# A change to a kernel

A Trainium2 kernel in Tile for eight cores. Each change is traced through the code before it is run; then its result is given, and at the end why.

## The inputs

From the reference program:

~~~python
kernel_name = 'mk_adaln_d1_jaxref_r4_a2eb44'
~~~

The reference program's inputs, by name, type and shape, before any split over the cores:

~~~text
L0_attn_x: bfloat16 [8, 1024, 256]
L0_attn_wq: bfloat16 [256, 256]
L0_attn_aq: bfloat16 [16, 256]
L0_attn_bq: bfloat16 [256, 16]
L0_attn_wk: bfloat16 [256, 256]
L0_attn_ak: bfloat16 [16, 256]
L0_attn_bk: bfloat16 [256, 16]
L0_attn_wv: bfloat16 [256, 256]
L0_attn_av: bfloat16 [16, 256]
L0_attn_bv: bfloat16 [256, 16]
L0_attn_wo: bfloat16 [256, 256]
L0_attn_ao: bfloat16 [16, 256]
L0_attn_bo: bfloat16 [256, 16]
L0_ffn_Wg: bfloat16 [4, 256]
L0_ffn_bg: bfloat16 [4]
L0_ffn_Wi: bfloat16 [1024, 256]
L0_ffn_Wo: bfloat16 [256, 1024]
L0_ffn_A: bfloat16 [4, 4, 256]
L0_ffn_B: bfloat16 [4, 1024, 4]
L0_c: bfloat16 [8, 256]
L0_wmod: bfloat16 [256, 1536]
~~~

## The kernel

This version passes the check below.

~~~python
import concourse.bass as bass
from concourse import mybir
BF = mybir.dt.bfloat16
F32 = mybir.dt.float32
ALU = mybir.AluOpType
AF = mybir.ActivationFunctionType
AX = mybir.AxisListType
PSUM = bass.MemoryType.PSUM
CW = 256
ORDER = (1, 2, 0, 3)
FIN = [(2, 3), (4, 5), (0, 1), (6,), (7,)]
SHIFT = 24.0
HIGH = 100.0
LOW = 46.0
LAG = 2
SLACK = 0.3
def input_shard_spec():
    b = ("core_a", "core_b", "hbm")
    return {"L0_attn_x": (b, None, None), "L0_c": (b, None)}
def kernel(tc, ins, outs):
    nc = tc.nc
    out = outs[0]
    x = ins["L0_attn_x"]
    ctxs = []
    def pool(*a, **k):
        p = tc.tile_pool(*a, **k)
        ctxs.append(p)
        return p.__enter__()
    cst = pool(name="cst", bufs=1)
    big = pool(name="big", bufs=1)
    wk_ = pool(name="work", bufs=2)
    pp = pool(name="pp", bufs=20)
    ps_c = pool(name="ps_c", bufs=1, space=PSUM)
    ps_a = pool(name="ps_a", bufs=7, space=PSUM)
    pe_cols = [0]
    def width(o):
        n = 1
        for d in o.shape[1:]:
            n *= d
        return n
    now = [0.0]
    free = {}
    step_end = [0.0]
    RATE = {"dve": (0.08, 1.05e-3), "pool": (0.15, 2.5e-3), "act": (0.06, 0.85e-3)}
    class Eng:
        def __init__(self, eng, key):
            self.eng, self.key = eng, key
        def __getattr__(self, name):
            f = getattr(self.eng, name)
            def call(*a, **k):
                o = a[0] if a else k["out"]
                n = width(a[1]) if name in ("tensor_reduce", "bn_stats") else width(o)
                b, r = RATE[self.key]
                i = a[1] if len(a) > 1 else k.get("in_")
                if self.key == "dve" and name in ("tensor_copy", "tensor_scalar") and o.dtype == BF and i.dtype == BF:
                    r *= 0.55
                free[self.key] = max(free.get(self.key, 0.0), now[0]) + b + r * n
                step_end[0] = max(step_end[0], free[self.key])
                return f(*a, **k)
            return call
    VE, GE, AE = Eng(nc.vector, "dve"), Eng(nc.gpsimd, "pool"), Eng(nc.scalar, "act")
    def mm(o, **k):
        pe_cols[0] += width(o)
        return nc.tensor.matmul(o, **k)
    def tr(o, i, idn):
        pe_cols[0] += width(o)
        return nc.tensor.transpose(o, i, idn)
    xs = big.tile([128, 8, 256], BF, name="xs")
    def ldx(a, b):
        nc.sync.dma_start(out=xs[:, a:b, :], in_=x[:, a * 128:b * 128].rearrange("o (t p) d -> p (o t) d", p=128))
    c2 = cst.tile([2, 128], BF, name="c2")
    wmod = big.tile([128, 2, 1536], BF, name="wmod")
    wsrc = ins["L0_wmod"].rearrange("(k p) n -> p k n", p=128)
    wraw = {n: big.tile([128, 2, 256], BF, name="w" + n) for n in "qkvo"}
    Aall = cst.tile([128, 256], BF, name="Aall")
    Ball = cst.tile([128, 2, 4, 32], BF, name="Ball")
    warm = cst.tile([1, 8], F32, name="warm")
    ones = cst.tile([128, 512], BF, name="ones")
    ident = cst.tile([128, 128], BF, name="ident")
    zer = cst.tile([128, 240], BF, name="zer")
    VE.memset(zer[:], 0.0)
    VE.memset(Ball[:], 0.0)
    VE.memset(warm[:], 0.0)
    VE.memset(ones[:], 1.0)
    VE.memset(Aall[:], 0.0)
    nc.gpsimd.affine_select(out=ident[:], in_=ones[:, 0:128], compare_op=ALU.is_equal, fill=0.0, base=0,
                            pattern=[[-1, 128]], channel_multiplier=1)
    def lda(n, eng):
        i = "qkvo".index(n)
        eng.dma_start(out=Aall[32 * i:32 * i + 16, :], in_=ins["L0_attn_a" + n][:, :])
    def ldb(n, eng):
        i = "qkvo".index(n)
        eng.dma_start(out=Ball[:, :, i, 0:16], in_=ins["L0_attn_b" + n].rearrange("(t p) r -> p t r", p=128))
    def ldw(n):
        nc.sync.dma_start(out=wraw[n][:], in_=ins["L0_attn_w" + n].rearrange("(t p) d -> p t d", p=128))
    ldx(2, 4)
    nc.sync.dma_start(out=c2[:], in_=ins["L0_c"].rearrange("o (k p) -> (o k) p", k=2))
    ldb("q", nc.scalar)
    ldb("k", nc.scalar)
    AE.activation(warm[:], warm[:], AF.Exp)
    ldb("v", nc.scalar)
    ldb("o", nc.scalar)
    nc.sync.dma_start(out=wmod[:, :, 0:512], in_=wsrc[:, :, 0:512])
    ldw("q")
    lda("q", nc.sync)
    ldw("k")
    lda("k", nc.sync)
    ldx(0, 2)
    ldw("v")
    lda("v", nc.sync)
    ldx(4, 8)
    lda("o", nc.sync)
    ldw("o")
    nc.sync.dma_start(out=wmod[:, :, 512:1536], in_=wsrc[:, :, 512:1536])
    WiS = big.tile([128, 8, 256], BF, name="WiS")
    nc.sync.dma_start(out=WiS[:], in_=ins["L0_ffn_Wi"].rearrange("(p j) d -> p j d", j=8))
    WoS = big.tile([128, 2, 1024], BF, name="WoS")
    nc.sync.dma_start(out=WoS[:], in_=ins["L0_ffn_Wo"].rearrange("(t p) f -> p t f", p=128))
    GA = cst.tile([128, 256], BF, name="GA")
    nc.gpsimd.memset(GA[:], 0.0)
    nc.sync.dma_start(out=GA[0:4, :], in_=ins["L0_ffn_Wg"][:, :])
    nc.sync.dma_start(out=GA[4:20, :], in_=ins["L0_ffn_A"].rearrange("e r d -> (e r) d"))
    Bf = cst.tile([128, 4, 8, 4], BF, name="Bf")
    nc.sync.dma_start(out=Bf[:], in_=ins["L0_ffn_B"].rearrange("e (p j) r -> p e j r", j=8))
    bgb = cst.tile([128, 4], BF, name="bgb")
    nc.sync.dma_start(out=bgb[:], in_=ins["L0_ffn_bg"][:].partition_broadcast(128))
    pj = cst.tile([128, 4], F32, name="pj")
    pmask = cst.tile([128, 2], F32, name="pmask")
    nc.gpsimd.memset(pj[:], 1.0)
    nc.gpsimd.affine_select(out=pj[:], in_=pj[:], pattern=[[-32, 4]], compare_op=ALU.is_ge, fill=0.0, base=0,
                            channel_multiplier=1)
    nc.gpsimd.affine_select(out=pj[:], in_=pj[:], pattern=[[32, 4]], compare_op=ALU.is_ge, fill=0.0, base=15,
                            channel_multiplier=-1)
    VE.tensor_reduce(pmask[:, 0:1], pj[:], AX.X, ALU.add)
    VE.tensor_scalar(pmask[:, 1:2], pmask[:, 0:1], -1.0, 1.0, ALU.mult, ALU.add)
    inj = cst.tile([128, 2], F32, name="inj")
    ij = cst.tile([128, 2, 4], F32, name="ij")
    nc.gpsimd.memset(ij[:], 1.0)
    nc.gpsimd.affine_select(out=ij[:], in_=ij[:], pattern=[[16, 2], [-32, 4]], compare_op=ALU.is_equal, fill=0.0, base=-16,
                            channel_multiplier=1)
    VE.tensor_reduce(inj[:], ij[:], AX.X, ALU.add)
    injq = cst.tile([128, 2], F32, name="injq")
    VE.tensor_scalar(injq[:], inj[:], -4.0 * SHIFT, None, ALU.mult)
    notinj = cst.tile([128, 2], F32, name="notinj")
    VE.tensor_scalar(notinj[:], inj[:], -1.0, 1.0, ALU.mult, ALU.add)
    bo = cst.tile([128, 2, 16], BF, name="bo")
    nc.gpsimd.memset(bo[:], 1.0)
    nc.gpsimd.affine_select(out=bo[:], in_=bo[:], pattern=[[128, 2], [-16, 16]], compare_op=ALU.is_ge, fill=0.0, base=0,
                            channel_multiplier=1)
    nc.gpsimd.affine_select(out=bo[:], in_=bo[:], pattern=[[-128, 2], [16, 16]], compare_op=ALU.is_ge, fill=0.0, base=15,
                            channel_multiplier=-1)
    neg = cst.tile([128, 128], BF, name="neg")
    nc.gpsimd.memset(neg[:], -1e30)
    nc.gpsimd.affine_select(out=neg[:], in_=neg[:], pattern=[[1, 128]], compare_op=ALU.is_ge, fill=0.0, base=-1,
                            channel_multiplier=-1)
    negT = cst.tile([128, 128], BF, name="negT")
    nc.gpsimd.memset(negT[:], -1e30)
    nc.gpsimd.affine_select(out=negT[:], in_=negT[:], pattern=[[-1, 128]], compare_op=ALU.is_ge, fill=0.0, base=-1,
                            channel_multiplier=1)
    mn = cst.tile([128, 2, 2, 128], BF, name="mn")
    nc.gpsimd.memset(mn[:], 0.0)
    thr = cst.tile([128, 4, 4], F32, name="thr")
    VE.memset(thr[:], 1.2e-38)
    for e in range(1, 4):
        VE.memset(thr[:, e, 0:e], 0.0)
    mhalf = cst.tile([128, 2], F32, name="mhalf")
    VE.memset(mhalf[:], -0.5)
    Vc = [big.tile([128, 2, 16, 17], BF, name=f"V{c}") for c in range(4)]
    lo_t = [cst.tile([128, len(f), 128], BF, name=f"lo{i}") for i, f in enumerate(FIN)]
    Bp2 = [cst.tile([128, 8, 128], BF, name=f"Bp2{i}") for i in range(2)]
    sT = cst.tile([128, 2, 2], BF, name="sT")
    def mk_silu():
        th = cst.tile([2, 128], F32, name="th")
        AE.activation(th[:], c2[:], AF.Tanh, scale=0.5)
        sl = cst.tile([2, 128], F32, name="sl")
        VE.scalar_tensor_tensor(sl[:], th[:], 1.0, c2[:], ALU.add, ALU.mult)
        sl2 = cst.tile([2, 2, 128], BF, name="sl2")
        VE.tensor_scalar(sl2[:, 0, :], sl[:], 0.5, None, ALU.mult)
        VE.scalar_tensor_tensor(sl2[:, 1, :], sl[:], 0.5, sl2[:, 0, :], ALU.mult, ALU.subtract)
        sT_ps = ps_a.tile([128, 4], BF, name="sT_ps", tag="a")
        for hl in range(2):
            tr(sT_ps[:, 2 * hl:2 * hl + 2], sl2[:, hl, :], ident[0:2, 0:2])
        VE.tensor_copy(sT[:], sT_ps[:].rearrange("p (a b) -> p a b", a=2))
    modc = cst.tile([128, 8], F32, name="modc")
    def mod_cols(first, col0):
        ps = ps_a.tile([128, 4], F32, name="modps", tag="a")
        for jj in range(2):
            for dt in range(2):
                for k in range(2):
                    for hl in range(2):
                        mm(ps[:, 2 * jj + dt:2 * jj + dt + 1],
                                         lhsT=wmod[:, k, (first + jj) * 256 + dt * 128:(first + jj) * 256 + dt * 128 + 128],
                                         rhs=sT[:, hl, k:k + 1], start=(k + hl == 0), stop=(k + hl == 2))
        VE.tensor_copy(modc[:, col0:col0 + 2], ps[:, 0:2])
        VE.tensor_scalar(modc[:, col0 + 2:col0 + 4], ps[:, 2:4], 1.0, None, ALU.add)
    hT = big.tile([128, 2, 1024], BF, name="hT")
    h2T = big.tile([128, 2, 1024], BF, name="h2T")
    x2 = big.tile([128, 8, 256], F32, name="x2")
    def ln_stats(src, ts):
        n = len(ts)
        mv = wk_.tile([128, 2, 2], F32, name="mv", bufs=4)
        for i, t in enumerate(ts):
            st = wk_.tile([128, 6], F32, name="st", bufs=4)
            VE.bn_stats(st[:], src[:, t, :])
            VE.bn_aggr(mv[:, i, :], st[:])
        ve = wk_.tile([128, 2], F32, name="ve", bufs=4)
        GE.tensor_scalar(ve[:, 0:n], mv[:, 0:n, 1], 1.0, 1e-5, ALU.mult, ALU.add)
        rs = wk_.tile([128, 2], F32, name="rs", bufs=4)
        GE.tensor_tensor(rs[:, 0:n], ve[:, 0:n], mhalf[:, 0:n], ALU.pow)
        return mv, rs
    def ln_norm(src, ts, mv, rs):
        xn = wk_.tile([128, 2, 256], BF, name="xn", bufs=4)
        for i, t in enumerate(ts):
            VE.tensor_scalar(xn[:, i, :], src[:, t, :], mv[:, i, 0:1], rs[:, i:i + 1], ALU.subtract, ALU.mult)
        return xn
    def ln_tr(xn, ts, dst, mcol, act=False):
        n = len(ts)
        if act:
            pst = [ps_a.tile([128, 256], BF, name="lnps", tag="a") for _ in range(2)]
        else:
            ps = ps_a.tile([128, 2, 256], BF, name="lnps", tag="a")
            pst = [ps[:, dt] for dt in range(2)]
        for dt in range(2):
            for i in range(n):
                tr(pst[dt][:, i * 128:(i + 1) * 128], xn[:, i, dt * 128:(dt + 1) * 128], ident[:])
        for dt in range(2):
            sc, bi = modc[:, mcol + 2 + dt:mcol + 3 + dt], modc[:, mcol + dt:mcol + dt + 1]
            o = dst[:, dt, ts[0] * 128:(ts[-1] + 1) * 128]
            if act and dt == 1:
                AE.activation(o, pst[dt][:, 0:128 * n], AF.Identity, scale=sc, bias=bi)
            else:
                VE.tensor_scalar(o, pst[dt][:, 0:128 * n], sc, bi, ALU.mult, ALU.add)
    Bt = cst.tile([128, 256], BF, name="Bt")
    WT = {}
    def mk_bt(lo, hi):
        bt_ps = ps_a.tile([128, 256], BF, name="bt_ps", tag="a")
        for ot in range(2):
            tr(bt_ps[lo:hi, ot * 128:(ot + 1) * 128],
                                Ball[:, ot, lo // 32:hi // 32].rearrange("p a b -> p (a b)"), ident[:])
        AE.mul(Bt[lo:hi], bt_ps[lo:hi], 1.0 / 16.0)
    def mkw(n):
        i = "qkvo".index(n)
        ps = ps_a.tile([128, 2, 256], F32, name="wps", tag="a")
        for dt in range(2):
            for ot in range(2):
                mm(ps[:, dt, ot * 128:(ot + 1) * 128], lhsT=wraw[n][:, ot, dt * 128:(dt + 1) * 128],
                                 rhs=ident[:], start=(dt + ot == 0), stop=False)
        for dt in range(2):
            mm(ps[:, dt, :], lhsT=Aall[32 * i:32 * i + 16, dt * 128:(dt + 1) * 128],
                             rhs=Bt[32 * i:32 * i + 16, :], start=False, stop=(dt == 1))
        WT[n] = big.tile([128, 2, 256], BF, name="WT" + n)
        return ps
    kX01 = [big.tile([128, 2, 512], BF, name=f"kX01{i}") for i in range(2)]
    kXc = {c: [big.tile([128, 2, 256], BF, name=f"kX{c}{i}") for i in range(2)] for c in (2, 3)}
    qXc = [[big.tile([128, 2, 256], BF, name=f"qX{c}{i}") for i in range(2)] for c in range(4)]
    def kx(par, kb):
        if kb < 4:
            return kX01[par][:, :, kb * 128:(kb + 1) * 128]
        return kXc[kb // 2][par][:, :, (kb % 2) * 128:(kb % 2 + 1) * 128]
    def qx(par, t):
        return qXc[t // 2][par][:, :, (t % 2) * 128:(t % 2 + 1) * 128]
    def proj_mm(p, n, mt, cols):
        for k in range(2):
            mm(p, lhsT=WT[n][:, k, mt * 128:(mt + 1) * 128], rhs=hT[:, k, cols], start=(k == 0), stop=(k == 1))
    def proj_v(c, act=False):
        p = ps_a.tile([128, 2, 256], F32, name="vp", tag="a")
        for mt in range(2):
            for k in range(2):
                mm(p[:, mt, :], lhsT=hT[:, k, c * CW + mt * 128:c * CW + (mt + 1) * 128],
                   rhs=WT["v"][:, k, :], start=(k == 0), stop=(k == 1))
        o, i = Vc[c][:, :, :, 0:16], p[:].rearrange("p t (h d) -> p t h d", d=16)
        if act:
            AE.copy(o, i)
        else:
            VE.tensor_copy(o, i)
    def split(dst, src, ic, eng):
        for par in range(2):
            eng.tensor_scalar(dst[par][:], src[:], pmask[:, par:par + 1], ic[:, par:par + 1], ALU.mult, ALU.add)
    def proj_f(n, c):
        p = ps_a.tile([128, 2, 256], F32, name=n + "p", tag="a")
        for mt in range(2):
            proj_mm(p[:, mt, :], n, mt, slice(c * CW, (c + 1) * CW))
        f = wk_.tile([128, 2, 256], BF, name=n + "f")
        VE.tensor_copy(f[:], p[:])
        return f
    def g_exact(t):
        mx = wk_.tile([128, 4, 4], F32, name="mx")
        for kb in [t] + list(range(t)):
            for jp in (0, 2):
                ps = [ps_a.tile([128, 4, 128], F32, name="Sn", tag="a") for _ in range(2)]
                if kb == t:
                    for p in ps:
                        mm(p[:], lhsT=ident[:], rhs=neg[:].unsqueeze(1).to_broadcast([128, 4, 128]), start=True, stop=False,
                           skip_group_check=True)
                for mt in range(2):
                    for par in range(2):
                        for j in (jp, jp + 1):
                            r = slice(32 * j, 32 * j + 32)
                            nc.tensor.matmul(ps[j - jp][:, 2 * mt + par, :], lhsT=qx(par, t)[r, mt, :],
                                             rhs=kx(par, kb)[r, mt, :], start=(kb != t), stop=True, skip_group_check=True)
                for j in (jp, jp + 1):
                    if kb == t:
                        VE.tensor_reduce(mx[:, j, :], ps[j - jp][:], AX.X, ALU.max)
                    else:
                        m2 = wk_.tile([128, 4], F32, name="m2")
                        VE.tensor_reduce(m2[:], ps[j - jp][:], AX.X, ALU.max)
                        VE.tensor_tensor(mx[:, j, :], mx[:, j, :], m2[:], ALU.max)
                yield
        set_nat(mx)
        yield
        set_rows(t, ps_a.tile([128, 2, 2, 128], BF, name="mnT", tag="a"))
        yield
    def set_nat(mx):
        for par in range(2):
            o = mn[:, par].rearrange("p m (j r) -> p m j r", r=32)[:, :, :, 16 * (1 - par)]
            VE.tensor_scalar(o, mx[:].rearrange("p j (m r) -> p m j r", r=2)[:, :, :, par], 4.0 * SHIFT, -1.0,
                                    ALU.add, ALU.mult)
    def set_rows(t, ps):
        for par in range(2):
            for mt in range(2):
                tr(ps[:, par, mt, :], mn[:, par, mt, :], ident[:])
        for par in range(2):
            VE.scalar_tensor_tensor(qx(par, t), qx(par, t), notinj[:, par:par + 1], ps[:, par], ALU.mult, ALU.add)
    def exact_fallback(t, banks, trb):
        mx = wk_.tile([128, 4, 4], F32, name="mx")
        n = (t + 1) * 128
        for j in range(4):
            r = slice(32 * j, 32 * j + 32)
            for i in range(4):
                mt, par = divmod(i, 2)
                for b, k0 in enumerate(range(0, n, 512)):
                    ps, k1 = banks[b], min(n, k0 + 512)
                    for s0, tl in ((0, kX01), (512, kXc[2]), (768, kXc[3])):
                        a, e = max(k0, s0), min(k1, s0 + tl[0].shape[2])
                        if a < e:
                            nc.tensor.matmul(ps[:, a - k0:e - k0], lhsT=qx(par, t)[r, mt, :], rhs=tl[par][r, mt, a - s0:e - s0],
                                             start=True, stop=(e < n), skip_group_check=True)
                    if k1 == n:
                        nc.tensor.matmul(ps[:, n - 128 - k0:n - k0], lhsT=ident[:], rhs=neg[:], start=False, stop=True,
                                         skip_group_check=True)
                    if b == 0:
                        VE.tensor_reduce(mx[:, j, i:i + 1], ps[:, 0:k1 - k0], AX.X, ALU.max)
                    else:
                        m2 = wk_.tile([128, 4], F32, name="m2")
                        VE.tensor_reduce(m2[:, 0:1], ps[:, 0:k1 - k0], AX.X, ALU.max)
                        VE.tensor_tensor(mx[:, j, i:i + 1], mx[:, j, i:i + 1], m2[:, 0:1], ALU.max)
        set_nat(mx)
        set_rows(t, trb)
    kmx = cst.tile([16, 1], F32, name="kmx")
    kbs = cst.tile([16, 1], F32, name="kbs")
    flg = {c: cst.tile([1, 1], mybir.dt.int32, name=f"flg{c}") for c in (1, 2, 3)}
    def flag(c, qm):
        kc = wk_.tile([16, 1], F32, name="kc")
        VE.scalar_tensor_tensor(kc[:], kmx[:], 1.0 / (16.0 * HIGH * HIGH), kbs[:], ALU.mult, ALU.max)
        vi = wk_.tile([16, 1], BF, name="vi")
        VE.tensor_scalar(vi[:], qm, kc[:], 1.0, ALU.mult, ALU.is_ge)
        return vi
    def flag_mm(c, vi):
        ps = ps_a.tile([1, 1], F32, name="vps", tag="a")
        mm(ps[:], lhsT=vi[:], rhs=ones[0:16, 0:1], start=True, stop=True)
        VE.tensor_copy(flg[c][:], ps[:])
    flag_reg = {}
    def guard(t):
        c = t // 2
        if c not in flag_reg:
            flag_reg[c] = nc.values_load(flg[c][0:1, 0:1], min_val=0, max_val=16)
        banks = [ps_a.tile([128, 512], F32, name="Sn", tag="a") for _ in range(1 if t < 4 else 2)]
        trb = ps_a.tile([128, 2, 2, 128], BF, name="mnT", tag="a")
        kept = dict(free), pe_cols[0]
        with tc.If(flag_reg[c] > 0):
            exact_fallback(t, banks, trb)
        free.update(kept[0])
        pe_cols[0] = kept[1]
    def g_proj(c):
        ts = (2 * c, 2 * c + 1)
        mv, rs = ln_stats(xs, ts)
        yield
        yield
        xn = ln_norm(xs, ts, mv, rs)
        yield
        ln_tr(xn, ts, hT, 0)
        yield
        kf = proj_f("k", c)
        sk = wk_.tile([128, 2, 256], BF, name="sk")
        GE.tensor_tensor(sk[:], kf[:], kf[:], ALU.mult)
        yield
        split(kXc[c], kf, inj, VE)
        qf = proj_f("q", c)
        sq = wk_.tile([128, 2, 256], BF, name="sq")
        GE.tensor_tensor(sq[:], qf[:], qf[:], ALU.mult)
        yield
        split(qXc[c], qf, injq, VE if c == 2 else GE)
        proj_v(c)
        yield
        ps = ps_a.tile([16, 2, 256], F32, name="nps", tag="a")
        for i, f in enumerate((sk, sq)):
            for mt in range(2):
                mm(ps[:, i, :], lhsT=bo[:, mt, :], rhs=f[:, mt, :], start=(mt == 0), stop=(mt == 1))
        nm = wk_.tile([16, 2], F32, name="nm")
        VE.tensor_reduce(nm[:], ps[:], AX.X, ALU.max)
        VE.tensor_tensor(kmx[:], kmx[:], nm[:, 0:1], ALU.max)
        vi = flag(c, nm[:, 1:2])
        yield
        yield
        flag_mm(c, vi)
        done.add(c)
        yield
    quads = []
    for c in ORDER:
        for t in (2 * c, 2 * c + 1):
            order = [t] + list(range(t))
            for n, kb in enumerate(order):
                quads.append((t, kb, n == 0, n == len(order) - 1))
    Sx, Px, cns, cxs = {}, {}, {}, [None]
    def q_scores(u):
        t, kb, first, last = quads[u]
        Sx[u] = [ps_a.tile([128, 2, 2, 128], F32, name="S", tag="a") for _ in range(4)]
        for jp in (0, 2):
            for mt in range(2):
                for par in range(2):
                    for j in (jp, jp + 1):
                        r = slice(32 * j, 32 * j + 32)
                        nc.tensor.matmul(Sx[u][j][:, mt, par, :], lhsT=kx(par, kb)[r, mt, :],
                                         rhs=qx(par, t)[r, mt, :], start=(kb != t or mt + par == 0), stop=(kb != t),
                                         skip_group_check=True)
        if kb == t:
            for j in range(4):
                mm(Sx[u][j][:].rearrange("p m r q -> p (m r) q"), lhsT=ident[:],
                   rhs=negT[:].unsqueeze(1).to_broadcast([128, 4, 128]), start=False, stop=True, skip_group_check=True)
    def q_exp(u):
        t, kb, first, last = quads[u]
        S = Sx.pop(u)
        Px[u] = []
        for j in range(4):
            P = pp.tile([128, 4, 128], BF, name="P")
            Px[u].append(P)
            AE.activation(P[:], S[j][:].rearrange("p m r q -> p (m r) q"), AF.Exp, scale=0.25)
    def q_pv(u):
        t, kb, first, last = quads[u]
        Ps = Px.pop(u)
        if first:
            cxs[0] = ps_c.tile([128, 512], F32, name="cx")
        cx = cxs[0][:, 0:272].rearrange("p (j m r e) -> p j m r e", j=4, m=2, r=2)
        for j in range(4):
            for m in range(2):
                for par in range(2):
                    i = 2 * m + par
                    nc.tensor.matmul(cx[:, j, m, par, :], lhsT=Ps[j][:, i, :], rhs=Vc[kb // 2][:, kb % 2, 8 * m + 2 * j + par, :],
                                     start=(first and j + i == 0), stop=(last and j + i == 6), skip_group_check=True)
        if last:
            rc = wk_.tile([128, 4, 2, 2], F32, name="rc")
            VE.reciprocal(rc[:], cx[:, :, :, :, 16])
            cn = cns[t] = wk_.tile([128, 2, 4, 2, 16], BF, name="cn", bufs=8)
            for m in range(2):
                VE.tensor_tensor(cn[:, m], cx[:, :, m, :, 0:16],
                                        rc[:, :, m].unsqueeze(3).to_broadcast([128, 4, 2, 16]), ALU.mult)
            for i, f in enumerate(FIN):
                if f[-1] == t:
                    add(g_finish(i), 10 + i)
    gsb = cst.tile([128, 2, 256], F32, name="gsb")
    WiT = big.tile([128, 2, 8, 128], BF, name="WiT")
    WoT = big.tile([128, 8, 256], BF, name="WoT")
    GAT = cst.tile([128, 2, 20], BF, name="GAT")
    BT = [big.tile([128, 8, 128], BF, name=f"BT{i}") for i in range(2)]
    flock = []
    half = [0]
    done = set()
    srep = cst.tile([128, 2, 2, 128], BF, name="srep")
    graw = cst.tile([128, 512], F32, name="graw")
    gm = cst.tile([128, 512], F32, name="gm")
    sg = cst.tile([128, 512], F32, name="sg")
    def gate_mm():
        for i, j in enumerate((2, 5)):
            gp = ps_a.tile([128, 256], F32, name="gp", tag="a")
            for k in range(2):
                for hl in range(2):
                    mm(gp[:], lhsT=srep[:, hl, k, :], rhs=wmod[:, k, j * 256:(j + 1) * 256],
                       start=(k + hl == 0), stop=(k + hl == 2))
            AE.copy(graw[:, i * 256:(i + 1) * 256], gp[:])
    def gates():
        ga_ = gsb[:].rearrange("p a b -> p (a b)")
        GE.tensor_scalar(gm[:], graw[:], 0.25, None, ALU.max)
        GE.tensor_scalar(sg[:], graw[:], 0.0, None, ALU.is_ge)
        yield
        GE.tensor_scalar(ga_, graw[:], -0.25, None, ALU.min)
        GE.tensor_tensor(gm[:], gm[:], ga_, ALU.subtract)
        yield
        GE.tensor_tensor(gm[:], gm[:], sg[:], ALU.mult)
        GE.tensor_tensor(ga_, ga_, gm[:], ALU.add)
        yield
    def g_prep():
        mod_cols(3, 4)
        while 2 not in done:
            yield
        yield from gates()
        while free["pool"] > now[0] + 3:
            yield
        ps = mkw("o")
        VE.tensor_tensor(WT["o"][:], ps[:], gsb[:, 0:1, :].to_broadcast([128, 2, 256]), ALU.mult)
        done.add("out")
        yield
        for k in range(2):
            ps = ps_a.tile([128, 8, 128], BF, name="wips", tag="a")
            for j in range(8):
                tr(ps[:, j, :], WiS[:, j, k * 128:(k + 1) * 128], ident[:])
            VE.tensor_copy(WiT[:, k], ps[:])
            yield
        ps = ps_a.tile([128, 2, 128], BF, name="gaps", tag="a")
        for k in range(2):
            tr(ps[:, k, :], GA[:, k * 128:(k + 1) * 128], ident[:])
        VE.tensor_copy(GAT[:], ps[:, :, 0:20])
        Bs = Bf[:].rearrange("p e j r -> p j e r")
        v4 = lambda i, o0: Bp2[i][:, :, o0:o0 + 16].rearrange("p j (e r) -> p j e r", r=4)
        GE.tensor_copy(v4(0, 0), Bs)
        GE.tensor_copy(v4(1, 16), Bs)
        GE.tensor_scalar(v4(1, 0), Bs, -1.0, None, ALU.mult)
        yield
        for jh in range(2):
            ps = ps_a.tile([128, 4, 256], BF, name="wops", tag="a")
            for j in range(4):
                for t in range(2):
                    src = WoS[:, t, :].rearrange("p (q j) -> p j q", j=8)[:, jh * 4 + j, :]
                    tr(ps[:, j, t * 128:(t + 1) * 128], src, ident[:])
            VE.tensor_tensor(WoT[:, jh * 4:(jh + 1) * 4, :], ps[:], gsb[:, 1:2, :].to_broadcast([128, 4, 256]), ALU.mult)
            yield
        for i in range(2):
            ps = ps_a.tile([128, 8, 128], BF, name="btps", tag="a")
            for j in range(8):
                tr(ps[:, j, :], Bp2[i][:, j, :], ident[:])
            VE.tensor_copy(BT[i][:], ps[:])
            yield
        done.add("ffn")
    every = [big.tile([128, 8, 256 * len(f)], BF, name=f"ev{i}") for i, f in enumerate(FIN)]
    obs = [big.tile([128, len(f), 256], BF, name=f"ob{i}") for i, f in enumerate(FIN)]
    def dummy(n, w=512):
        d = ps_a.tile([128, 512], F32, name="warmup", tag="a")
        for _ in range(n):
            mm(d[:, 0:w], lhsT=ones[:, 0:128], rhs=ones[:, 0:w], start=True, stop=True)
    def g_finish(fi):
        ts = FIN[fi]
        n = len(ts)
        W = 128 * n
        tsl = slice(ts[0], ts[-1] + 1)
        hs = slice(ts[0] * 128, (ts[-1] + 1) * 128)
        tail = fi == len(FIN) - 1
        yield
        if not tail:
            yield
        while "out" not in done:
            yield
        cT = wk_.tile([128, 2, 256], BF, name="cT")
        ps2 = ps_a.tile([128, 2, 2, 128], BF, name="cps2", tag="a")
        for i, t in enumerate(ts):
            for k in range(2):
                tr(ps2[:, k, i, :], cns[t][:, k].rearrange("p j r d -> p (j r d)"), ident[:])
        VE.tensor_copy(cT[:, :, 0:W], ps2[:, :, 0:n].rearrange("p k t q -> p k (t q)"))
        if tail:
            dummy(2)
        yield
        op = ps_a.tile([128, 2, 256], F32, name="op", tag="a")
        for i in range(n):
            for k in range(2):
                mm(op[:, i, :], lhsT=cT[:, k, i * 128:(i + 1) * 128], rhs=WT["o"][:, k, :],
                                 start=(k == 0), stop=(k == 1))
        VE.tensor_tensor(x2[:, tsl, :], op[:, 0:n], xs[:, tsl, :], ALU.add)
        if tail:
            dummy(12)
        yield
        mv, rs = ln_stats(x2, ts)
        yield
        if not tail:
            yield
        xn = ln_norm(x2, ts, mv, rs)
        yield
        ln_tr(xn, ts, h2T, 4, act=tail)
        yield
        while "ffn" not in done:
            yield
        rp = ps_a.tile([128, 2, 20], F32, name="rp", tag="a")
        for i, t in enumerate(ts):
            for k in range(2):
                mm(rp[:, i, :], lhsT=h2T[:, k, t * 128:(t + 1) * 128], rhs=GAT[:, k, :],
                                 start=(k == 0), stop=(k == 1))
        nf = 512 // W
        def f_base(ps, b):
            for f in range(nf):
                for k in range(2):
                    mm(ps[:, f, :], lhsT=WiT[:, k, nf * b + f, :], rhs=h2T[:, k, hs],
                                     start=(f + k == 0), stop=False)
        def f_lora(ps, b, s):
            for f in range(nf):
                mm(ps[:, f, :], lhsT=BT[s][:, nf * b + f, :], rhs=lT[:, 0:W], start=False,
                                 stop=(f == nf - 1), skip_group_check=(s == 1))
        if tail:
            St = [ps_a.tile([128, nf, W], F32, name="Sf", tag="a") for _ in range(2)]
            for b in range(2):
                f_base(St[b], b)
            dummy(4)
        sh = [128, n, 4]
        R = wk_.tile([128, 2, 20], F32, name="R", bufs=3)
        L = wk_.tile([128, 2, 4], F32, name="L")
        VE.tensor_tensor(L[:, 0:n], rp[:, 0:n, 0:4], bgb[:].unsqueeze(1).to_broadcast(sh), ALU.add)
        VE.tensor_copy(R[:, 0:n, 4:20], rp[:, 0:n, 4:20])
        Ln = L[:, 0:n]
        D = wk_.tile([128, 2, 4, 4], F32, name="D")
        VE.tensor_tensor(D[:, 0:n], Ln.unsqueeze(2).to_broadcast([128, n, 4, 4]),
                                Ln.unsqueeze(3).to_broadcast([128, n, 4, 4]), ALU.subtract)
        m1 = wk_.tile([128, 2], F32, name="m1")
        VE.tensor_reduce(m1[:, 0:n], Ln, AX.X, ALU.max)
        VE.tensor_tensor(D[:, 0:n], D[:, 0:n], thr[:].unsqueeze(1).to_broadcast([128, n, 4, 4]), ALU.is_ge)
        d = wk_.tile([128, 2, 4], F32, name="d")
        VE.tensor_tensor(d[:, 0:n], Ln, m1[:, 0:n].unsqueeze(2).to_broadcast(sh), ALU.subtract)
        rank = wk_.tile([128, 2, 4], F32, name="rank")
        VE.tensor_reduce(rank[:, 0:n], D[:, 0:n], AX.X, ALU.add)
        ex = wk_.tile([128, 2, 2, 4], F32, name="ex")
        if tail:
            AE.activation(ex[:, 0, 0:n], d[:, 0:n], AF.Exp)
        lo = lo_t[fi]
        rk4 = rank[:, 0:n].unsqueeze(3).to_broadcast([128, n, 4, 4])
        low = R[:, 0:n, 4:20].rearrange("p t (e r) -> p t e r", r=4)
        for s in range(2):
            VE.scalar_tensor_tensor(lo[:, :, 16 * s:16 * s + 16].rearrange("p t (e r) -> p t e r", r=4), rk4, float(s),
                                           low, ALU.is_equal, ALU.mult)
        yield
        if not tail:
            yield
            AE.activation(ex[:, 0, 0:n], d[:, 0:n], AF.Exp)
        lps = ps_a.tile([128, 2, 128], BF, name="lps", tag="a")
        for i in range(n):
            tr(lps[:, i, :], lo[:, i, :], ident[:])
        lT = wk_.tile([128, 256], BF, name="lT")
        VE.tensor_copy(lT[:, 0:W], lps[:, 0:n].rearrange("p t q -> p (t q)"))
        VE.scalar_tensor_tensor(ex[:, 1, 0:n], rank[:, 0:n], 1.0, ex[:, 0, 0:n], ALU.is_equal, ALU.mult)
        zr = wk_.tile([128, 2, 2], F32, name="zr", bufs=3)
        VE.tensor_reduce(zr[:, :, 0:n], ex[:, :, 0:n], AX.X, ALU.add)
        w = wk_.tile([128, 2, 2], F32, name="w", bufs=3)
        VE.reciprocal(w[:, 0, 0:n], zr[:, 0, 0:n])
        if tail:
            VE.tensor_tensor(w[:, 1, 0:n], w[:, 0, 0:n], zr[:, 1, 0:n], ALU.mult)
        else:
            rrep = wk_.tile([128, 2, 128], BF, name="rrep")
            for i in range(n):
                VE.tensor_scalar(rrep[:, i, :], ones[:, 0:128], zr[:, 1, i:i + 1], None, ALU.mult)
            yield
            rb_ps = ps_a.tile([128, 256], F32, name="rb_ps", tag="a")
            for i in range(n):
                mm(rb_ps[:, i * 128:(i + 1) * 128], lhsT=rrep[:, i, :], rhs=ident[:], start=True, stop=True)
            rb = wk_.tile([128, 256], BF, name="rb")
            VE.tensor_copy(rb[:, 0:W], rb_ps[:, 0:W])
            rbb = rb[:, 0:W].unsqueeze(1).to_broadcast([128, nf, W])
        rr = [wk_.tile([128, 8, W], BF, name=f"rr{s}{n}") for s in range(2)]
        if not tail:
            yield
            while flock:
                yield
            flock.append(fi)
            pss = {}
            for b in range(8 // nf + 1):
                if b < 8 // nf:
                    pss[b] = ps_a.tile([128, nf, W], F32, name="fps", tag="a")
                    f_base(pss[b], b)
                    f_lora(pss[b], b, 0)
                    VE.tensor_scalar(rr[0][:, nf * b:nf * b + nf, :], pss[b][:], 0.0, None, ALU.max)
                if b:
                    ps, js = pss.pop(b - 1), slice(nf * (b - 1), nf * b)
                    f_lora(ps, b - 1, 1)
                    VE.scalar_tensor_tensor(rr[1][:, js, :], ps[:], 0.0, rbb, ALU.max, ALU.mult)
                    GE.tensor_tensor(rr[0][:, js, :], rr[0][:, js, :], rr[1][:, js, :], ALU.add)
                yield
            yield
            po = ps_a.tile([128, 2, 256], F32, name="po", tag="a")
            for i in range(n):
                for jh in range(2):
                    for j in range(4 * jh, 4 * jh + 4):
                        mm(po[:, i, :], lhsT=rr[0][:, j, i * 128:(i + 1) * 128], rhs=WoT[:, j, :],
                                         start=(j == 0), stop=(j == 7))
                    yield
            for i in range(n):
                VE.scalar_tensor_tensor(obs[fi][:, i, :], po[:, i, :], w[:, 0, i:i + 1], x2[:, ts[i], :], ALU.mult, ALU.add)
            flock.pop()
        else:
            for s in range(2):
                for b in range(2):
                    f_lora(St[b], b, s)
                    o = rr[s][:, nf * b:nf * b + nf, :]
                    if (s + b) % 2 == 0:
                        AE.activation(o, St[b][:], AF.Relu)
                    else:
                        VE.tensor_scalar(o, St[b][:], 0.0, None, ALU.max)
            for i in range(n):
                pos = []
                for s in range(2):
                    po = ps_a.tile([128, 256], F32, name="po", tag="a")
                    pos.append(po)
                    for j in range(8):
                        mm(po[:], lhsT=rr[s][:, j, i * 128:(i + 1) * 128], rhs=WoT[:, j, :],
                                         start=(j == 0), stop=(j == 7))
                tm = wk_.tile([128, 256], F32, name="tm")
                VE.scalar_tensor_tensor(tm[:], pos[0][:], w[:, 0, i:i + 1], x2[:, ts[i], :], ALU.mult, ALU.add)
                VE.scalar_tensor_tensor(obs[fi][:, i, :], pos[1][:], w[:, 1, i:i + 1], tm[:], ALU.mult, ALU.add)
        cc.remote_dma_broadcast_einops(every[fi][:], obs[fi][:].rearrange("p t d -> p (t d)"), remote_sem=cc.sems[fi],
                                       repeat="R p f -> S p R f")
    E = mybir.EngineType
    with tc.collective(replica_groups=[list(range(8))], shared_outs=[e[:] for e in every], sems=len(FIN)) as cc:
        with tc.manual_schedule(engines={E.PE, E.Activation, E.DVE, E.Pool}):
            gens = []
            def add(g, pr):
                gens.append([pr, now[0], g])
                gens.sort(key=lambda e: e[0])
            def step(e):
                step_end[0] = now[0]
                try:
                    next(e[2])
                    e[1] = step_end[0] + 0.15
                except StopIteration:
                    gens.remove(e)
            def phase(budget=1e9):
                c0 = pe_cols[0]
                fin = [e for e in gens if e[0] >= 10][2:]
                for e in list(gens):
                    if e not in fin and e[1] <= now[0] + SLACK and pe_cols[0] - c0 < budget:
                        step(e)
            def drain(g):
                for e in list(gens):
                    if e[2] is g:
                        while e in gens:
                            now[0] = max(now[0], e[1])
                            step(e)
            def g_zero():
                qf = proj_f("q", 0)
                yield
                yield
                split(qXc[0], qf, injq, GE)
                yield
                for t in (0, 1):
                    yield from g_exact(t)
            pjg = {2: g_proj(2), 0: g_zero(), 3: g_proj(3)}
            t0, t1 = (2, 3), (0, 1)
            dummy(9)
            st0 = ln_stats(xs, t0)
            mk_silu()
            mk_bt(0, 64)
            xn0 = ln_norm(xs, t0, *st0)
            mod_cols(0, 0)
            for c in range(4):
                nc.gpsimd.memset(Vc[c][:, :, :, 16:17], 1.0)
            GE.tensor_copy(srep[:], sT[:].unsqueeze(3).to_broadcast([128, 2, 2, 128]))
            dummy(2)
            psq = mkw("q")
            AE.copy(WT["q"][:], psq[:])
            st1 = ln_stats(xs, t1)
            for i in range(2):
                nc.gpsimd.memset(Bp2[i][:], 0.0)
            for i in range(len(FIN)):
                nc.gpsimd.memset(lo_t[i][:], 0.0)
            psk = mkw("k")
            VE.tensor_copy(WT["k"][:], psk[:])
            dummy(2)
            xn1 = ln_norm(xs, t1, *st1)
            pst = [ps_a.tile([128, 512], BF, name="lnps", tag="a") for _ in range(2)]
            for ts, xn in ((t0, xn0), (t1, xn1)):
                for dt in range(2):
                    for i, t in enumerate(ts):
                        tr(pst[dt][:, t * 128:(t + 1) * 128], xn[:, i, dt * 128:(dt + 1) * 128], ident[:])
            VE.tensor_scalar(hT[:, 0, 0:512], pst[0][:], modc[:, 2:3], modc[:, 0:1], ALU.mult, ALU.add)
            AE.activation(hT[:, 1, 0:512], pst[1][:], AF.Identity, scale=modc[:, 3:4], bias=modc[:, 1:2])
            mk_bt(64, 128)
            hs_ps = ps_a.tile([128, 2], F32, name="hs_ps", tag="a")
            for dt in range(2):
                for i in range(2):
                    mm(hs_ps[:, dt:dt + 1], lhsT=xn1[:, i, dt * 128:(dt + 1) * 128], rhs=ones[:, 0:1], start=(i == 0), stop=(i == 1))
            dummy(2)
            kp = [ps_a.tile([128, 512], F32, name="kp", tag="a") for _ in range(2)]
            for mt in range(2):
                proj_mm(kp[mt][:], "k", mt, slice(0, 512))
            qp = [ps_a.tile([128, 256], F32, name="qp", tag="a") for _ in range(2)]
            for mt in range(2):
                proj_mm(qp[mt][:], "q", mt, slice(256, 512))
            sk0 = cst.tile([128, 2, 512], BF, name="sk0")
            sq0 = cst.tile([128, 2, 256], BF, name="sq0")
            hb = cst.tile([128, 2], F32, name="hb")
            VE.scalar_tensor_tensor(hb[:], hs_ps[:], 1.0 / 256.0, modc[:, 2:4], ALU.mult, ALU.mult)
            hbb = cst.tile([128, 2], BF, name="hbb")
            VE.tensor_tensor(hbb[:], hb[:], modc[:, 0:2], ALU.add)
            for par in range(2):
                VE.tensor_scalar(kX01[par][:, 0, :], kp[0][:], pmask[:, par:par + 1], inj[:, par:par + 1], ALU.mult, ALU.add)
            for d, s_, mt in ((sk0, kp, 1), (sq0, qp, 1), (sk0, kp, 0), (sq0, qp, 0)):
                AE.activation(d[:, mt, :], s_[mt][:], AF.Square)
            kb_ps = ps_a.tile([128, 2], F32, name="kb_ps", tag="a")
            for mt in range(2):
                for k in range(2):
                    mm(kb_ps[:, mt:mt + 1], lhsT=WT["k"][:, k, mt * 128:(mt + 1) * 128], rhs=hbb[:, k:k + 1],
                       start=(k == 0), stop=(k == 1))
            skb = cst.tile([128, 2], BF, name="skb")
            AE.activation(skb[:], kb_ps[:], AF.Square)
            dummy(4)
            nps = ps_a.tile([16, 512], F32, name="nps", tag="a")
            for mt in (1, 0):
                mm(nps[:], lhsT=bo[:, mt, :], rhs=sk0[:, mt, :], start=(mt == 1), stop=(mt == 0))
            npq = ps_a.tile([16, 257], F32, name="npq", tag="a")
            for mt in (1, 0):
                mm(npq[:, 0:256], lhsT=bo[:, mt, :], rhs=sq0[:, mt, :], start=(mt == 1), stop=(mt == 0))
            for mt in range(2):
                mm(npq[:, 256:257], lhsT=bo[:, mt, :], rhs=skb[:, mt:mt + 1], start=(mt == 0), stop=(mt == 1))
            for par in range(2):
                AE.activation(kX01[par][:, 1, :], kp[1][:], AF.Identity, scale=pmask[:, par:par + 1], bias=inj[:, par:par + 1])
            VE.tensor_reduce(kmx[:], nps[:], AX.X, ALU.max)
            qm = cst.tile([16, 1], F32, name="qm")
            VE.tensor_reduce(qm[:], npq[:, 0:256], AX.X, ALU.max)
            VE.tensor_scalar(kbs[:], npq[:, 256:257], 1.0 / (16.0 * LOW * LOW), None, ALU.mult)
            vi = flag(1, qm[:])
            VE.tensor_scalar(qXc[1][0][:, 0, :], qp[0][:], pmask[:, 0:1], injq[:, 0:1], ALU.mult, ALU.add)
            for par in range(2):
                AE.activation(qXc[1][par][:, 1, :], qp[1][:], AF.Identity, scale=pmask[:, par:par + 1], bias=injq[:, par:par + 1])
            dummy(5)
            flag_mm(1, vi)
            VE.tensor_scalar(qXc[1][1][:, 0, :], qp[0][:], pmask[:, 1:2], injq[:, 1:2], ALU.mult, ALU.add)
            add(pjg[2], 0)
            psv = mkw("v")
            AE.copy(WT["v"][:], psv[:])
            guard(2)
            guard(3)
            q_scores(0)
            q_exp(0)
            step(gens[0])
            proj_v(1)
            step(gens[0])
            gate_mm()
            step(gens[0])
            q_scores(1)
            q_exp(1)
            proj_v(0)
            step(gens[0])
            q_scores(2)
            free.update(dve=1.0, pool=3.0, act=0.0)
            for e in gens:
                e[1] = 1.0
            add(g_prep(), 1)
            first_q = {c: min(i for i, q in enumerate(quads) if q[0] // 2 == c) for c in ORDER}
            PAD = 1900
            for u in range(2, len(quads) + LAG):
                t_start, c_start = now[0], pe_cols[0]
                free["act"] = max(free["act"], now[0])
                if u < len(quads):
                    q_exp(u)
                phase(900)
                for c in ORDER[1:]:
                    if u + 4 == first_q[c]:
                        drain(pjg[c])
                        if c == 2:
                            add(pjg[0], 3)
                            add(pjg[3], 4)
                    if u + 3 == first_q[c] and c != 0:
                        guard(2 * c)
                    if u + 2 == first_q[c] and c != 0:
                        guard(2 * c + 1)
                if u + 1 < len(quads):
                    q_scores(u + 1)
                q_pv(u - LAG)
                now[0] += 0.95
                half[0] = 1
                phase(900)
                half[0] = 0
                while u < len(quads) and pe_cols[0] - c_start < PAD and not quads[u - LAG][3]:
                    mm(cxs[0][:, 272:512], lhsT=ones[:, 0:128], rhs=zer[:], start=False, stop=False, skip_group_check=True)
                now[0] = max(now[0] + 0.95, free["act"] - 0.5, t_start + 1.2 + (pe_cols[0] - c_start) / 2200.0)
            while gens:
                phase()
                now[0] += 0.5
        for i, f in enumerate(FIN):
            cc.wait_inc(cc.sems[i], 16, acquire=[every[i][:]])
            for k, t in enumerate(f):
                nc.sync.dma_start(out=out[:, t * 128:(t + 1) * 128, :].rearrange("r p d -> p r d"),
                                  in_=every[i][:, :, k * 256:(k + 1) * 256])
    for p in reversed(ctxs):
        p.__exit__(None, None, None)
~~~

## The check

Each version is built for the chip and then run in the instruction-level simulator with its race detector on. The run must end, and the outputs must be finite and agree with the reference within bounds. A version can fail by a data race, a semaphore race, a deadlock, NaN or inf, wrong values, a read of memory that it has not written, or a refusal by the build. The simulator fills memory that was never written with NaN and refuses most reads of bytes that still belong to an earlier tile. Tile gives a tile its slot at its first write; tiles of one tag take their slots in the order in which the code first writes them, while other ready work may be reordered; a deadlock over slots is found when the kernel is built. The race detector takes semaphore waits and drains, with what follows from them, as order. Queue order serves between TensorE's matmuls and transposes, except in the row-tile case below; on another engine it does not order a compute instruction's write after an earlier compute instruction's read, whatever the distance. It also counts as data races, when nothing orders them, two engines on one PSUM bank and 32-partition quadrant, reads included; two matmuls from different row tiles of one tiling mode into one bank and quadrant; and two Pool instructions in which different Q7 cores both read or both write the same 16 partitions, the cores being counted from each operand's start partition. A wait on an engine's compute instruction covers its earlier compute instructions. Most reads of SBUF or PSUM bytes last written under another tensor's name are refused, padding included.

## Change 1, to the kernel above

~~~diff
--- before.py
+++ after.py
@@ -12,7 +12,7 @@
 SHIFT = 24.0
 HIGH = 100.0
 LOW = 46.0
-LAG = 2
+LAG = 1
 SLACK = 0.3
 def input_shard_spec():
     b = ("core_a", "core_b", "hbm")
@@ -28,8 +28,8 @@
         return p.__enter__()
     cst = pool(name="cst", bufs=1)
     big = pool(name="big", bufs=1)
-    wk_ = pool(name="work", bufs=2)
-    pp = pool(name="pp", bufs=20)
+    wk_ = pool(name="work", bufs=3)
+    pp = pool(name="pp", bufs=12)
     ps_c = pool(name="ps_c", bufs=1, space=PSUM)
     ps_a = pool(name="ps_a", bufs=7, space=PSUM)
     pe_cols = [0]
@@ -280,7 +280,7 @@
         p = ps_a.tile([128, 2, 256], F32, name=n + "p", tag="a")
         for mt in range(2):
             proj_mm(p[:, mt, :], n, mt, slice(c * CW, (c + 1) * CW))
-        f = wk_.tile([128, 2, 256], BF, name=n + "f")
+        f = wk_.tile([128, 2, 256], BF, name=n + "f", bufs=2)
         VE.tensor_copy(f[:], p[:])
         return f
     def g_exact(t):
@@ -381,12 +381,12 @@
         ln_tr(xn, ts, hT, 0)
         yield
         kf = proj_f("k", c)
-        sk = wk_.tile([128, 2, 256], BF, name="sk")
+        sk = wk_.tile([128, 2, 256], BF, name="sk", bufs=2)
         GE.tensor_tensor(sk[:], kf[:], kf[:], ALU.mult)
         yield
         split(kXc[c], kf, inj, VE)
         qf = proj_f("q", c)
-        sq = wk_.tile([128, 2, 256], BF, name="sq")
+        sq = wk_.tile([128, 2, 256], BF, name="sq", bufs=2)
         GE.tensor_tensor(sq[:], qf[:], qf[:], ALU.mult)
         yield
         split(qXc[c], qf, injq, VE if c == 2 else GE)
@@ -648,10 +648,10 @@
             rb = wk_.tile([128, 256], BF, name="rb")
             VE.tensor_copy(rb[:, 0:W], rb_ps[:, 0:W])
             rbb = rb[:, 0:W].unsqueeze(1).to_broadcast([128, nf, W])
-        rr = [wk_.tile([128, 8, W], BF, name=f"rr{s}{n}") for s in range(2)]
+        rr = [wk_.tile([128, 8, W], BF, name=f"rr{s}{n}", bufs=(3 - s if n == 2 else 2)) for s in range(2)]
         if not tail:
             yield
-            while flock:
+            while len(flock) > 1:
                 yield
             flock.append(fi)
             pss = {}
@@ -695,7 +695,7 @@
                     for j in range(8):
                         mm(po[:], lhsT=rr[s][:, j, i * 128:(i + 1) * 128], rhs=WoT[:, j, :],
                                          start=(j == 0), stop=(j == 7))
-                tm = wk_.tile([128, 256], F32, name="tm")
+                tm = wk_.tile([128, 256], F32, name="tm", bufs=1)
                 VE.scalar_tensor_tensor(tm[:], pos[0][:], w[:, 0, i:i + 1], x2[:, ts[i], :], ALU.mult, ALU.add)
                 VE.scalar_tensor_tensor(obs[fi][:, i, :], pos[1][:], w[:, 1, i:i + 1], tm[:], ALU.mult, ALU.add)
         cc.remote_dma_broadcast_einops(every[fi][:], obs[fi][:].rearrange("p t d -> p (t d)"), remote_sem=cc.sems[fi],
@@ -716,7 +716,7 @@
                     gens.remove(e)
             def phase(budget=1e9):
                 c0 = pe_cols[0]
-                fin = [e for e in gens if e[0] >= 10][2:]
+                fin = [e for e in gens if e[0] >= 10][3:]
                 for e in list(gens):
                     if e not in fin and e[1] <= now[0] + SLACK and pe_cols[0] - c0 < budget:
                         step(e)
@@ -838,6 +838,7 @@
             add(g_prep(), 1)
             first_q = {c: min(i for i, q in enumerate(quads) if q[0] // 2 == c) for c in ORDER}
             PAD = 1900
+            q_pv(0)
             for u in range(2, len(quads) + LAG):
                 t_start, c_start = now[0], pe_cols[0]
                 free["act"] = max(free["act"], now[0])
@@ -845,14 +846,13 @@
                     q_exp(u)
                 phase(900)
                 for c in ORDER[1:]:
-                    if u + 4 == first_q[c]:
+                    if u + 3 == first_q[c]:
                         drain(pjg[c])
                         if c == 2:
-                            add(pjg[0], 3)
+                            add(pjg[0], 2)
                             add(pjg[3], 4)
-                    if u + 3 == first_q[c] and c != 0:
+                    if u + 2 == first_q[c] and c != 0:
                         guard(2 * c)
-                    if u + 2 == first_q[c] and c != 0:
                         guard(2 * c + 1)
                 if u + 1 < len(quads):
                     q_scores(u + 1)
~~~

### Trace

**1. The hunks.**
- `LAG = 1`: q_pv follows q_exp by one quad, so `P` and `cx` timing change.
- Work pool default 2 to 3; `pp` 20 to 12.
- `kf`/`qf`, `sk`, `sq` pinned at 2.
- `rr02` gets 3 slots, `rr12`, `rr01`, `rr11` 2.
- `len(flock) > 1`: two finishers may be in the FFN block, touching `fps`, `po`, `rr`.
- `tm` gets one slot.
- `[3:]`: three finishers are stepped.
- `q_pv(0)` before the loop.
- Drain at `u + 3`, both guards at `u + 2`; `pjg[0]` priority 2.

**2. Quad indices.** Order t = 2, 3, 4, 5, 0, 1, 6, 7 with t+1 quads each: starts 0, 3, 7, 12, 18, 19, 21, 28; 36 in total. So `first_q` is 7 for c=2, 18 for c=0, 21 for c=3. The loop is `range(2, 37)`. With `q_pv(0)` before it, u=2 does q_pv(1), u=18 does q_pv(17), u=36 does q_pv(35). Each quad is done once. `quads[u - LAG][3]` stays in range.

**3. Is anything unwritten when `q_pv(0)` runs?** quads[0] = (2, 2, True, False). It reads `Vc[1][:, 0]`, columns 0:16 from `proj_v(1)` and column 16 from the memset to 1.0; both are emitted earlier. `Px[0]` comes from `q_exp(0)`. `cx` is made because `first` holds. Its first matmul has start=True, which by the Trainium skill's PSUM page clears the bank's bits, so the other columns overwrite and later quads add. Closed.

**4. `P` slots.** q_exp(u) writes 4 tiles while quad u-1 still holds 4: 8 live. Even before the loop, q_exp(0) and q_exp(1) hold 8. Twelve slots suffice. q_exp(u) reuses slots of quad u-3, read by q_pv(u-3), earlier on the PE queue. No cycle.

**5. `cx` with one slot.** At u=7, q_pv(6) is last and emits `VE.reciprocal` and two multiplies reading `cx`. The padding matmul is skipped by `not quads[u-LAG][3]`. At u=8, q_pv(7) writes a new `cx` and waits for those DVE reads, all emitted earlier. Padding then touches only 272:512 of the new tile. Closed.

**6. Guards and drains.** c=2: drain at u=4, guards 4 and 5 at u=5, q_scores(7) at u=6. c=0: drain at u=15, q_scores(18) at u=17. c=3: drain at u=18, guards at u=19, q_scores(21) at u=20. Outside the guards, every `flg[c]`, `kXc[c]`, `qXc[c]` and `Vc[c]` write is emitted by its drain, before `values_load` and the scores. `pjg[0]` and `pjg[3]` are added at u=4, before their drains. For t=4, n=640 reads kX01 and kXc[2] only; for t=6, n=896 adds kXc[3], drained already.
Back-to-back guards each take 2 `Sn` and 1 `mnT`; q_exp(u) is already emitted, so S(u) is freed without help from later code. The first guard's tiles have their last uses before the second. Guards 2 and 3 have the same adjacency.

**7. Do two flock holders overrun the seven `a` banks?** A holder keeps one `fps` across each yield (pss[b] waits for f_lora 1) and holds two for a moment when the next is made; later it keeps one `po`. In the second phase S(u+1) holds 4. Two holders: 4 + 2 + 1 transient = 7. A third finisher's `rp`, `op`, `cps2`, `lnps`, `lps`, `rb_ps` are consumed in the step that makes them: also 7. q_scores itself: 2 + 4 = 6.

**8. Does g_exact add two banks on top?** It takes two `Sn` in one step, so with two holders the sum would be 8. But fin 1 is added by q_pv(17) at u=18, and g_zero is drained at u=15; only fin 0 can hold then: 4 + 1 + 2 = 7. Even a wait there would be served by the later q_exp on ACT, whose scores are already on PE and whose P slots are free; the ACT work in phases, the non-tail `ex`, reads `d` of an earlier step. Closed.

**9. Tail banks.** fin 4 is added at u=36, when no further scores exist. Two holders 2, `rp` 1, `St` 2, `dummy` 1 make 6. Across the yield St keeps 2; a holder's extra `fps` makes 5, `lps` fits as well. `po` twice follows the Relu reads of St. Closed.

**10. SBUF slots held across yields.** At most three finishers are stepped, and a finished one has emitted its reads. `lT`, `rb`, `rrep`, `d`, `rank`, `ex`, `cT` now have 3; `R`, `w`, `zr` had 3 already; `mv`, `rs`, `xn` have 4, enough for three finishers and one projection. `rr` gets its slots at its first write, inside flock, so at most two live: `rr12` 2 and `rr02` 3 serve. `rr01`/`rr11` serve fin 3 and the tail with 2. `kf`, `qf`, `sk`, `sq` have at most two users, since g_proj(2) is drained at u=4 and g_zero uses only `qf`. `tm` is written once, because the tail has n=1.

**11. flock bookkeeping.** `flock.pop()` may remove another's index, but only the length is tested. fin 3 (three block trips) can finish before fin 2 (five). Its broadcast then goes out first; each has its own `cc.sems[fi]`, `every[fi]` and `obs[fi]`, and the final waits name each semaphore separately. Closed.

**12. Space.** `pp` gives back 8 × 1024 = 8192 bytes per partition. `rr02` adds 4096, `tm` gives back 1024. The third slots add 1024 (`cT`) + 3 × 512 (`lT`, `rrep`, `rb`) + under 600 for the small ones, about 3.1 KiB. The total falls.

**13. Races.** No new operand pair or engine appears; waits follow the tiles. S, Sn and fps banks are read by ACT or DVE before reuse, so a later row-tiled matmul in such a bank is ordered through that reader. The Pool in-place add on `rr0` starts at partition 0 for all operands, hence the same cores. No order is lost.

**14. Weighing.** No fault survived. The riskiest access is the second concurrent `fps` in PSUM beside four score banks; it closes at seven because `while len(flock) > 1` limits holders to two and `drain(pjg[0])` ends g_exact before a second holder can exist. The forecast is a pass, the residual risk being a slot deadlock.

Verdict before the run: it passes the check (chance of passing: 85 in 100).

### Result

The version passed the check.

## Why change 1 passed

A near version deadlocked:

~~~text
concourse.bass_interp.DeadlockException: Deadlock detected!
Tile rr01_3858 (needed by I-3864, InstActivation from kernel.py::59) is waiting for a slot of tag 'rr01' (without tag= or offset=, a tile's tag is its name) of pool 'work' (bufs=1); all of that tag's slots are held by rr01_3742.
If the tiles on a line above must be live at the same time, raise bufs= for their tag or give some of them another tag.
Core 0, ins I-3870, InstMatmult from kernel.py::64 deadlocked waiting for instruction I-3864, InstActivation from kernel.py::59 to complete in instruction I-3870
[cut]
~~~

From that version to this one:

~~~diff
--- before.py
+++ after.py
@@ -649,5 +649,5 @@
             VE.tensor_copy(rb[:, 0:W], rb_ps[:, 0:W])
             rbb = rb[:, 0:W].unsqueeze(1).to_broadcast([128, nf, W])
-        rr = [wk_.tile([128, 8, W], BF, name=f"rr{s}{n}", bufs=(3 - s if n == 2 else 1)) for s in range(2)]
+        rr = [wk_.tile([128, 8, W], BF, name=f"rr{s}{n}", bufs=(3 - s if n == 2 else 2)) for s in range(2)]
         if not tail:
             yield
~~~

It could most easily have broken at the two finishers with `n == 1`, fin 3 (t=6) and the tail (t=7). Both name their tiles `rr01` and `rr11`, and the tail's `else` branch takes its slots without looking at `flock`. Fin 3 first writes `rr[0]` in its block loop, then yields. Its `po` matmuls, the last readers of `rr[0]`, come in later steps. The tail can be stepped in between.

The line that keeps it right is `bufs=(3 - s if n == 2 else 2)`: two tiles of each tag, two slots.

The near version differs only in `else 1`. Its message says `rr01_3858`, needed by the activation I-3864, waits for the one slot held by `rr01_3742`: likely the tail's first `AE.activation(o, St[b][:], AF.Relu)` and fin 3's tile. The matmul I-3870 waits for I-3864; counting four `f_lora` matmuls and one `tensor_scalar` between, it is likely the first `f_lora(St[0], 0, 1)`, overwriting the bank the Relu reads. The manual schedule covers `E.PE`, so fin 3's `po` matmuls stand behind it, and the slot is never freed.

The deciding rule, from the message and code: where a tile's last access is a read, its slot is freed only by that last reader, so where all of that tag's slots are held, the last reader that is to free one must not be queued behind the new tile's users. The old kernel had two slots by the pool default.

On a chip. No chip run of this version is shown, and a pass in the simulator leaves that open.

The trace in hindsight. The forecast was right. Step 10 decided it: "`rr01`/`rr11` serve fin 3 and the tail with 2" is the count whose loss deadlocks the near version, though the trace closed it without saying that the tail bypasses `flock` or which matmul would stall. Recounted and holding: 36 quads with starts 0, 3, 7, 12, 18, 19, 21, 28; seven PSUM banks (4 + 2 + 1); block trips five against three; space −8192 + 4096 − 1024 + 3136 = −1984 bytes. Step 14 ranked the second `fps` as the riskiest access, while the near run shows that `rr01` had no slot to spare. The result settles the residual doubt over a slot deadlock at build. No step rested on left-out lines.

To carry over. When generators under a manual schedule are allowed to overlap, count for each tag every user that holds a tile across a yield and every user that can first write one meanwhile, including a branch that skips the lock, and where the tag has fewer slots than that, check that the old tile's last reader is not queued behind the new tile's users.
